# A change to a kernel

A Trainium2 kernel in raw Bass. Each change is traced through the code before it is run; then its result is given, and at the end why.

## The inputs

From the reference program:

~~~python
kernel_name = 'mk_decoder_postln_d2_seqx_r8_8f6f4b'
~~~

The reference program's inputs, by name, type and shape:

~~~text
x: float32 [4, 256, 128]
ctx_512: float32 [4, 256, 64]
L0_attn_W_qkv: float32 [384, 128]
L0_attn_W_out: float32 [128, 128]
L0_xattn_ln1_g: float32 [128]
L0_xattn_ln1_b: float32 [128]
L0_xattn_ln2_g: float32 [128]
L0_xattn_ln2_b: float32 [128]
L0_xattn_a1_wq: float32 [16, 128, 32]
L0_xattn_a1_wk: float32 [16, 128, 32]
L0_xattn_a1_wv: float32 [16, 128, 32]
L0_xattn_a1_li1_w: float32 [512, 128]
L0_xattn_a1_li1_b: float32 [128]
L0_xattn_a1_lnx_g: float32 [128]
L0_xattn_a1_lnx_b: float32 [128]
L0_xattn_a1_lny_g: float32 [128]
L0_xattn_a1_lny_b: float32 [128]
L0_xattn_a1_ln3_g: float32 [128]
L0_xattn_a1_ln3_b: float32 [128]
L0_xattn_a1_li2_w: float32 [128, 512]
L0_xattn_a1_li2_b: float32 [512]
L0_xattn_a1_li3_w: float32 [512, 128]
L0_xattn_a1_li3_b: float32 [128]
L0_xattn_a2_wq: float32 [16, 128, 32]
L0_xattn_a2_wk: float32 [16, 64, 32]
L0_xattn_a2_wv: float32 [16, 64, 32]
L0_xattn_a2_li1_w: float32 [512, 128]
L0_xattn_a2_li1_b: float32 [128]
L0_xattn_a2_lnx_g: float32 [128]
L0_xattn_a2_lnx_b: float32 [128]
L0_xattn_a2_lny_g: float32 [64]
L0_xattn_a2_lny_b: float32 [64]
L0_xattn_a2_ln3_g: float32 [128]
L0_xattn_a2_ln3_b: float32 [128]
L0_xattn_a2_li2_w: float32 [128, 512]
L0_xattn_a2_li2_b: float32 [512]
L0_xattn_a2_li3_w: float32 [512, 128]
L0_xattn_a2_li3_b: float32 [128]
L0_ffn_router_w: float32 [128, 16]
L0_ffn_router_b: float32 [16]
L0_ffn_w1: float32 [16, 128, 256]
L0_ffn_b1: float32 [16, 256]
L0_ffn_w2: float32 [16, 256, 128]
L0_ffn_b2: float32 [16, 128]
L1_attn_W_K: float32 [16, 64, 128]
L1_attn_W_Q: float32 [16, 64, 128]
L1_attn_W_V: float32 [16, 64, 128]
L1_attn_W_O: float32 [128, 1024]
L1_xattn_Wq: float32 [128, 128]
L1_xattn_bq: float32 [128]
L1_xattn_Wk: float32 [64, 128]
L1_xattn_bk: float32 [128]
L1_xattn_Wv: float32 [64, 128]
L1_xattn_bv: float32 [128]
L1_xattn_Wo: float32 [128, 128]
L1_xattn_bo: float32 [128]
L1_ffn_Wr: float32 [128, 8]
L1_ffn_W1: float32 [8, 128, 512]
L1_ffn_b1: float32 [8, 512]
L1_ffn_W2: float32 [8, 512, 128]
L1_ffn_b2: float32 [8, 128]
~~~

## The kernel

This version passes the check below. Parts that the changes do not touch are left out, as marked.

~~~python
import concourse.bass as bass
from concourse import mybir
from contextlib import ExitStack
import numpy as np
fp32 = mybir.dt.float32
bf16 = mybir.dt.bfloat16
f32r = mybir.dt.float32r
u32 = mybir.dt.uint32
ALU = mybir.AluOpType
ACT = mybir.ActivationFunctionType
AX = mybir.AxisListType
P = 128
NB, T, C, CC = 4, 256, 128, 64
TT = T // P
HEADS = 16
EPS = 1e-5
BUCKET = 64
HD0 = C // HEADS
HD = 32
E0, K0, I0 = 16, 4, 256
E1, I1 = 8, 512
CAP = int(T / E1 * 1.25)
SLOT = 64
UNIT = 4
# ... lines 25 to 27 left out
for _n, _w in [("ln1_g", C), ("ln1_b", C), ("ln2_g", C), ("ln2_b", C), ("a1_li1_b", C), ("a1_li3_b", C),
               ("a2_li1_b", C), ("a2_li3_b", C), ("bo", C), ("router_b", E0), ("bv", HEADS * HD)]:
# ... lines 30 to 32 left out
for _n, _w in [("a1_lnx_g", 1), ("a1_lnx_b", 1), ("a1_lny_g", 1), ("a1_lny_b", 1), ("a1_ln3_g", 1), ("a1_ln3_b", 1),
               ("a1_li2_b", 4), ("a2_lnx_g", 1), ("a2_lnx_b", 1), ("a2_lny_g", 1), ("a2_lny_b", 1), ("a2_ln3_g", 1),
               ("a2_ln3_b", 1), ("a2_li2_b", 4), ("ffn0_b1", 2 * E0), ("ffn1_b1", 4 * E1), ("bq", 4), ("bk", 4),
               ("bq_lo", 4), ("bk_lo", 4), ("q_lo", 1), ("k_lo", 1)]:
    COLS[_n] = (sum(w for _, w in COLS.values()), _w)
# ... lines 38 to 44 stand in the diff
    p, f = np.arange(P)[:, None], np.arange(P)[None, :]
    later = (p > f)
    parts = {
        "ident": p == f, "same_head": p // HD0 == f // HD0,
        "head_of": p // HD0 == np.arange(HEADS)[None, :],
        "later_key": np.concatenate([later, np.ones((P, P)), later], 1),
# ... lines 51 to 57 stand in the diff
    r, f = np.arange(P)[:, None] % 64, np.arange(P)[None, :]
    parts = (f // 2 == r, np.where(f // 2 > r, -1e10, 0.0), f == 2 * r, np.where(f == 2 * r + 1, -1e10, 0.0))
    return np.concatenate([np.asarray(x, np.float32) for x in parts], 1)
WEIGHTS = {
    "l0": {"qkv": (C, 3 * C), "wout": (C, C)},
    "a1": {"a1_wq": (C, 512), "a1_wk": (C, 512), "a1_wv": (C, 512), "a1_li1": (P, 512), "a1_li2": (C, 512), "a1_li3": (P, 512)},
    "ctx": {"ctx_wk": (2 * CC, 512), "ctx_wv": (2 * CC, 512)},
    "a2": {"a2_wq": (C, 512), "a2_li1": (P, 512), "a2_li2": (C, 512), "a2_li3": (P, 512)},
    "m0": {"router": (C, E0), "ffn0_b2": (E0, C)},
# ... lines 67 to 74 left out
ATTENTIONS = [
    dict(name="a1", d=32, scale=32 ** -0.5, kind="keep_later", wq="a1_wq", wk="a1_wk", wv="a1_wv", wo="a1_li1", group="a1"),
    dict(name="a2", d=32, scale=32 ** -0.5, kind="full", wq="a2_wq", wk="ctx_wk", wv="ctx_wv", wo="a2_li1", group="a2"),
    dict(name="l1", d=64, scale=1 / 8, kind="causal", wq="l1_wq", wk="l1_wk", wv="l1_wv", wo="l1_wo", group="l1"),
    dict(name="lx", d=32, scale=8 ** -0.5, kind="full", wq="lx_wq", wk="ctx_wk", wv="ctx_wv", wo="lx_wo", group="lx"),
]
A1, A2, L1, LX = range(4)
EXP_AND_LN = "natural_log_exp_and_others"
SHIFT_LAG = 9
TURN_AT, SUMS_AT, INVERT_AT, VALUES_AT, REFINE_AT, DIVIDE_AT = 6, 15, 16, 17, 17, 18
# ... lines 85 to 91 stand in the diff
PAIRS = HEADS // 2
LAG = 3
RING = LAG + 1
TURNED = 4
# ... lines 96 to 106 stand in the diff
    return after_at(NB + b) + 19 if b < 2 else after_at(2 * NB - 1) + 20
def settle_at(b):
    return M0_AT + E0 * (b + 1) + UP_LAG
def causal_in_at(b):
# ... lines 111 to 113 left out
def cross_in_at(b):
    return L1_AT + PAIRS * b + 18 if b < 2 else LX_AT + HEADS * (b - 2) + 26
# ... lines 116 to 119 left out
def head_of(slot):
    if 0 <= slot < STACK_HEADS:
        return slot
    if 0 <= slot - LX_AT < NB * HEADS:
        return STACK_HEADS + slot - LX_AT
    return None
def unit_of(slot, at):
    n = head_of(slot - at)
    return n // UNIT if n is not None and n % UNIT == 0 else None
def stream_of(n):
    return n // HEADS if n < STACK_HEADS else LX * NB + (n - STACK_HEADS) // HEADS
# ... lines 131 to 148 stand in the diff
            + [Side(cross_values_at(b), cross_values(b)) for b in B] + [Side(mix_at(b), mix(b)) for b in B])
def through_slots(front, beside, back):
    for slot in range(FIRST, LAST + 1):
        front(slot)
# ... lines 153 to 155 left out
def decoder(nc, A, out):
    ctx = ExitStack()
    with ctx:
        def sb(name, shape, dt=fp32):
            return ctx.enter_context(nc.sbuf_tensor(name, shape, dt))
        def sem(name):
            return ctx.enter_context(nc.semaphore(name))
        def per_batch(name, shape, n=NB, dt=fp32):
            return [sb(f"{name}{b}", shape, dt) for b in range(n)]
        W = {}
# ... lines 166 to 172 left out
        for n, at in L1_IN_A1.items():
# ... lines 174 to 179 left out
        def const(n):
            return consts[:, CONSTS[n][0]:CONSTS[n][0] + CONSTS[n][1]]
        ident = const("ident")
        pair_of16, later_pair16, first_of16, second_of16 = (sb(n, [P, P], bf16) for n in ("pair_of16", "later_pair16",
                                                                                         "first_of16", "second_of16"))
        X, R, Z, U = (per_batch(n, [P, TT, C]) for n in ("X", "R", "Z", "U"))
        BIASED = per_batch("BIASED", [P, TT, C], 2)
# ... lines 187 to 193 stand in the diff
        OB = sb("OB", [P, 8, T])
        HE = sb("HE", [P, 2048])
        shift_cols = sb("shift_cols", [P, 4, TT, UNIT])
        shift_rows = sb("shift_rows", [P, 4, T], f32r)
        choice = shift_rows[3 * HD:3 * HD + UNIT, :, :]
# ... lines 199 to 202 left out
        sb("arena", [P, 20480 + 16])
        def arena(name, word, shape, dt=fp32):
            return nc.alloc_sbuf_tensor_at(name, shape, dt, offset=arena_at + 4 * word)
        place = [2048 * k for k in range(UNIT_SLOTS)]
        EXP_AT, PART_AT = 12288, 16384
        SQ = [arena(f"stacked_q{k}", place[k], [3 * HD + UNIT, UNIT, T], f32r) for k in range(UNIT_SLOTS)]
        SK = [arena(f"stacked_k{k}", place[k] + 1024, [3 * HD + UNIT, UNIT, T], f32r) for k in range(UNIT_SLOTS)]
        exps = arena("exps", EXP_AT, [P, EXPS, TT, T])
        halves = {n: arena(n, PART_AT + 1024 * k, [P, UNIT, T]) for k, n in enumerate(("q_hi", "q_lo", "k_hi", "k_lo"))}
        mask_parts = OB[:, 0:2, :].rearrange("p a b -> p (a b)")
# ... lines 213 to 226 left out
        def carve(flat, at, *shape):
            size = int(np.prod(shape))
# ... lines 229 to 231 left out
            if len(shape) == 3:
                v = v.rearrange("p (a b c) -> p a b c", b=shape[1], c=shape[2])
            return v
        kept = [carve(VB[k // 4], 1024 + 256 * (k % 4), TT, P) for k in range(EXPS)]
# ... lines 236 to 242 stand in the diff
        HB = [carve(HE, 1024 * k, 4, T) for k in range(2)]
        HX = [carve(HE, 512 * k, 8, SLOT) for k in range(4)]
        shifted0, expd0, combine0 = ([carve(small[b], at, TT, E0) for b in range(NB)] for at in (0, 32, 64))
        onehot0 = [carve(small[b], 96, TT, K0, E0) for b in range(NB)]
        combT = [Z[b][0:E0, :, :].rearrange("p t c -> p (t c)") for b in range(NB)]
# ... lines 248 to 253 left out
        SM = ctx.enter_context(nc.psum_tensor("SM", [P, 512], fp32))
        SO = ctx.enter_context(nc.psum_tensor("SO", [P, 512], fp32))
# ... lines 256 to 258 left out
        bank_filled = {r: [sem(f"{r}_filled{k}") for k in range(len(banks))] for r, banks in RINGS.items()}
        bank_emptied = {r: [sem(f"{r}_emptied{k}") for k in range(len(banks))] for r, banks in RINGS.items()}
        weights_in = {group: sem("in_" + group) for group in WEIGHTS}
        consts_in, mask_parts_in, masks_made, tables_in = (sem(n) for n in ("consts_in", "mask_parts_in", "masks_made",
# ... lines 263 to 269 stand in the diff
        kv_drawn, q_exp, q_normal, context_ready = (per_batch_sem(n) for n in ("kv_drawn", "q_exp", "q_normal",
                                                                               "context_ready"))
        variance_ready, rstd_ready, z_ready, u_ready, bias_ready = (
            per_batch_sem(n) for n in ("variance_ready", "rstd_ready", "z_ready", "u_ready", "bias_ready"))
        logits_shifted, logits_exp, chosen_ready, dispatch_ready, final_ready = (
            per_batch_sem(n) for n in ("logits_shifted", "logits_exp", "chosen_ready", "dispatch_ready", "final_ready"))
        hi_ready, packed_ready = sem("hi_ready"), sem("packed_ready")
        stacked = [sem(f"stacked{k}") for k in range(UNIT_SLOTS)]
        choice_in = sem("choice_in")
# ... lines 279 to 301 left out
        def wait_filled(eng, key):
            ring, k, turn = bank_of(key)
            eng.wait_ge(bank_filled[ring][k], turn + 1)
            return RINGS[ring][k]
        def emptied(key):
            ring, k, _ = bank_of(key)
            return bank_emptied[ring][k], 1
# ... lines 309 to 311 left out
        def wait_weights(eng, *groups):
            for group in groups:
                eng.wait_ge(weights_in[group], 16 * len(WEIGHTS[group]))
        BLOCKS = [(0, 0), (0, 1), (1, 1)]
        CAUSAL_PARTS = [(True, 0, 0, 0, T), (False, 1, T, P, P)]
        with nc.Block() as block:
            @block.tensor
            def _(pe):
                mm = nc.tensor.matmul
                def transposed(key, src, width=C):
                    g = fill(pe, "g", key)
                    for t in range(TT):
                        last = nc.tensor.transpose(g[0:width, t * P:(t + 1) * P], src[:, t, :], ident)
                    last.then_inc(*filled(key))
                def normal_transposed(b, n, src):
                    pe.wait_ge(z_ready[b], n)
# ... lines 328 to 334 stand in the diff
                            .then_inc(*filled(("qkv", b, t)))
# ... lines 336 to 342 stand in the diff
                    mm(g[:, w:2 * w], K0B[b][:, 0, :], V0B[b][:, 0, :], start=True, stop=True)
# ... lines 344 to 356 stand in the diff
                    w = C + HEADS
                    for n in (1, 2, 3):
                        r, t = BUCKET * (n % 2), n // 2
# ... lines 360 to 374 stand in the diff
                def drawn(key, w, src, kr, m):
                    g = fill(pe, "g", key)
                    for k in range(2):
                        c = 2 * m + k
                        last = mm(g[:, k * T:(k + 1) * T], w[kr, c * P:(c + 1) * P], src[kr, :], start=True, stop=True)
                    last.then_inc(*filled(key))
                def drawn_values(key, src, w, kr, t, h=0):
                    g = fill(pe, "g", key)
                    mm(g[:, :], src[kr, t * P:(t + 1) * P], w[kr, h * 512:(h + 1) * 512], start=True, stop=True)\
                        .then_inc(*filled(key))
                def project(s):
# ... lines 386 to 388 left out
                    if a == A2:
                        wait_weights(pe, "ctx")
                        wait_emptied(pe, ("CT", b))
# ... lines 392 to 472 left out
                def causal_in(b):
                    s, full = L1 * NB + b, slice(0, C)
# ... lines 475 to 490 left out
                def cross_in(b):
                    s = LX * NB + b
                    wait_weights(pe, "lx", "ctx")
# ... lines 494 to 504 left out
                def head_products(n):
# ... lines 506 to 510 left out
                    if n < STACK_HEADS:
                        if k == 0:
                            pe.wait_ge(stacked[U_ % UNIT_SLOTS], 96 * (U_ // UNIT_SLOTS + 1))
# ... lines 514 to 524 left out
                def turn_shifts(U_):
                    pe.wait_ge(head_max, UNIT * U_ + UNIT)
# ... lines 527 to 530 left out
                def transposed_products(n):
                    s, U_, k = stream_of(n), n // UNIT, n % UNIT
                    if n == 0:
                        pe.wait_ge(choice_in, 16 * UNIT_SLOTS)
# ... lines 535 to 547 left out
                def unit_sum(U_):
                    n = UNIT * U_
                    g = fill(pe, "unit", ("S", U_))
                    if stream_of(n) // NB == A1:
                        pe.wait_ge(head_exp, n + UNIT)
# ... lines 553 to 556 left out
                    else:
                        pe.wait_ge(kept_ready, n + UNIT)
# ... lines 559 to 562 left out
                def unit_values(U_):
# ... lines 564 to 572 left out
                    if s // NB == A1:
                        pe.wait_ge(kept_ready, n + UNIT)
# ... lines 575 to 577 left out
                    for first, end, kt, q0, w, masked in parts:
                        for k in range(UNIT):
                            slot, h = (n + k) % EXPS, h0 + k
                            src = kept[slot][:, kt, :] if masked else exps[:, slot, kt, q0:q0 + w]
# ... lines 582 to 610 left out
                def pair_scores(i):
                    b, c = divmod(i, PAIRS)
                    if i == 0:
                        pe.wait_ge(masks_made, 4)
                        for j in range(2):
                            wait_emptied(pe, ("up", NB * E0 - 1 - j))
                            wait_emptied(pe, ("down", NB * E0 - 1 - j))
# ... lines 618 to 641 left out
                def pair_values(u):
# ... lines 643 to 650 left out
                    if u == 0:
                        wait_emptied(pe, ("O", STACK_HEADS // UNIT - 1))
# ... lines 653 to 761 left out
            def _(act):
                fn = nc.scalar.activation
                def copied(key, dst, src, scale=1.0):
                    g = wait_filled(act, key)
                    fn(dst, src(g), ACT.Copy, scale=scale).then_inc(*emptied(key))
                def affine(key, dst, g_name, b_name, p=P):
                    g = wait_filled(act, key)
                    fn(dst[0:p, :], g[0:p, 0:T], ACT.Identity, scale=col(g_name, p=p), bias=col(b_name, p=p))\
                        .then_inc(*emptied(key))
                def tokens_turned(b, n):
                    copied(("T", b, n), XN[b][:, :], lambda g: g[:, 0:T])
# ... lines 773 to 784 stand in the diff
                        fn(K0B[b][:, t, :], g[:, C:2 * C], ACT.Exp)
                        fn(V0B[b][:, t, 0:C], g[:, 2 * C:3 * C], ACT.Copy).then_inc(kv_drawn[b], 1)
                    yield 1
# ... lines 788 to 800 stand in the diff
                        .then_inc(*emptied(("T", b, 1)))
                    yield 0
                def project(s):
                    at = ATTENTIONS[s // NB]
                    if s >= 1:
                        for U_ in range(first_unit(s) - 4, first_unit(s)):
                            act.wait_ge(stacked[U_ % UNIT_SLOTS], 96 * (U_ // UNIT_SLOTS + 1))
# ... lines 808 to 813 left out
                def after(s):
# ... lines 815 to 819 left out
                    for m in range(2):
# ... lines 821 to 824 left out
                        last.then_inc(*emptied(("li2", s, m)))
# ... lines 826 to 879 left out
                def shifts_turned(U_):
                    g = wait_filled(act, ("M", U_))
                    fn(shift_rows[0:UNIT, U_ % 4, :], g[0:UNIT, 0:T], ACT.Copy).then_inc(*emptied(("M", U_)))
                def gelu_up(i):
# ... lines 884 to 890 left out
                    last.then_inc(*emptied(("up", i)))
# ... lines 892 to 901 left out
                def sums_drawn(U_):
# ... lines 903 to 906 left out
                    fn(unit_inverse[:, U_ % 2, :], g[:, 0:T], ACT.Ln).then_inc(*emptied(("S", U_)))
                def head_exponential(n):
                    if n >= EXPS:
                        wait_filled(act, ("O", (n - EXPS) // UNIT))
# ... lines 911 to 946 left out
            def _(dve):
                v = nc.vector
                links = [0]
                def link(ins):
                    links[0] += 1
                    ins.then_inc(dve_chain, 1)
                    dve.wait_ge(dve_chain, links[0])
# ... lines 954 to 976 stand in the diff
                def gain_bias(x, g_name, b_name):
                    link(v.tensor_tensor(x[:, :, :], x[:, :, :], over_tiles(row(g_name)), ALU.mult))
                    return v.tensor_tensor(x[:, :, :], x[:, :, :], over_tiles(row(b_name)), ALU.add)
                def residual(key, dst, other):
                    g = wait_filled(dve, key)
                    v.tensor_tensor(dst[:, :, :], g[:, 0:TT * C].rearrange("p (t c) -> p t c", c=C),
                                    other[:, :, :], ALU.add).then_inc(*emptied(key))
                    wait_emptied(dve, key)
                def residual_part(key, b, t, other):
                    g = wait_filled(dve, key)
                    v.tensor_tensor(R[b][:, t, :], g[:, 0:C], other[:, t, :], ALU.add).then_inc(*emptied(key))
                    wait_emptied(dve, key)
                    return measure_part(b, R[b], t)
                def heads(x):
                    return x.rearrange("p (h d) -> p h d", d=HD0)
                def make_masks():
                    dve.wait_ge(mask_parts_in, 16)
# ... lines 994 to 1027 stand in the diff
                    link(v.tensor_reduce(s, heads(flat), axis=AX.X, op=ALU.add))
                    link(v.reciprocal(r, s))
# ... lines 1030 to 1036 stand in the diff
                        tile = g[r0:P, t * (C + HEADS):(t + 1) * (C + HEADS)]
                        s, r = small[b][r0:P, 96:112], small[b][r0:P, 112:128]
                        link(v.tensor_scalar(s, tile[:, C:C + HEADS], 1e-6, None, ALU.max))
                        link(v.reciprocal(r, s))
                        last = v.tensor_tensor(heads(Z[b][r0:P, t, :]), heads(tile[:, 0:C]),
                                               r.unsqueeze(2).to_broadcast([P - r0, HEADS, HD0]), ALU.mult)
# ... lines 1043 to 1061 stand in the diff
                        for m in range(2):
                            yield 2 * n + m
                            g = wait_filled(dve, (side, s, m))
                            dve.wait_ge(hi_ready, 4 * s + 2 * n + m + 1)
                            two_of = slice(2 * m, 2 * m + 2)
                            v.scalar_tensor_tensor(
# ... lines 1068 to 1070 left out
                                op0=ALU.mult, op1=ALU.subtract).then_inc(*emptied((side, s, m)))
                    for t in range(TT):
                        yield 14 + t
                        g = wait_filled(dve, ("v", s, t))
                        v.tensor_copy(values(s, t, 0, 512), g[:, :]).then_inc(*emptied(("v", s, t)))
                def after(s):
# ... lines 1077 to 1083 left out
                    normalise(b, R[b], Z[b]).then_inc(z_ready[b], 1)
# ... lines 1085 to 1090 left out
                    if a == A1:
                        link(normalise(b, R[b], U[b]))
                        yield 16
                        gain_bias(U[b], "ln2_g", "ln2_b").then_inc(u_ready[b], 1)
# ... lines 1095 to 1098 left out
                        normalise(b, U[b], Z[b]).then_inc(z_ready[b], 1)
                    else:
                        normalise(b, R[b], X[b]).then_inc(z_ready[b], 1)
                        yield 18
                        g = wait_filled(dve, ("r0", b))
                        v.tensor_tensor(shifted0[b], g[:, 0:TT * E0].rearrange("p (t e) -> p t e", e=E0),
                                        row("router_b").unsqueeze(1).to_broadcast([P, TT, E0]), ALU.add)\
                            .then_inc(*emptied(("r0", b)))
# ... lines 1107 to 1120 left out
                        last = v.tensor_tensor(onehot[:, t, :, :], const("iota_e")[:, 0:E].unsqueeze(1)
                                               .to_broadcast([P, k, E]),
                                               index8[b][:, t, 0:k].unsqueeze(2).to_broadcast([P, k, E]), ALU.is_equal)
# ... lines 1124 to 1128 left out
                def route(b):
# ... lines 1130 to 1136 left out
                    v.tensor_tensor(combine0[b], shifted0[b], two[b].unsqueeze(2).to_broadcast([P, TT, E0]),
                                    ALU.mult).then_inc(chosen_ready[b], 1)
                    yield 6
                    residual(("b2", b), R[b], X[b])
                def settle(b):
                    wait_emptied(dve, ("down", E0 * b + E0 - 1))
                    measure(b, R[b])
                    yield 1
                    normalise(b, R[b], X[b]).then_inc(z_ready[b], 1)
                def causal_in(b):
                    s = L1 * NB + b
                    for m in range(4):
                        yield m
                        g = wait_filled(dve, ("k", s, m))
                        v.tensor_copy(KC[b % 2][:, 2 * m:2 * m + 2, :].rearrange("p a b -> p (a b)"), g[:, :])\
                            .then_inc(*emptied(("k", s, m)))
                    for t in range(TT):
                        yield 6 + t
                        g = wait_filled(dve, ("v", s, t, 1))
                        v.tensor_copy(values(s, t, 512, 1024), g[:, :]).then_inc(*emptied(("v", s, t, 1)))
                def causal_out(b):
# ... lines 1158 to 1162 left out
                    normalise(b, R[b], X[b]).then_inc(z_ready[b], 1)
                def cross_in(b):
                    s = LX * NB + b
                    for n, (side, packed) in enumerate((("k", LK[b % 2]), ("q", LQ[b % 2]))):
                        for m in range(2):
# ... lines 1168 to 1174 left out
                            last.then_inc(*emptied((side, s, m)))
                def cross_values(b):
                    s = LX * NB + b
                    for t in range(TT):
                        g = wait_filled(dve, ("v", s, t))
                        v.tensor_tensor(values(s, t, 0, 512), g[:, :], row("bv"), ALU.add).then_inc(*emptied(("v", s, t)))
                        yield 1
                def mix(b):
# ... lines 1183 to 1189 left out
                    normalise(b, R[b], X[b]).then_inc(z_ready[b], 1)
                    yield 6
                    g = wait_filled(dve, ("r1", b))
                    v.tensor_copy(shifted1[b], g[:, 0:TT * E1].rearrange("p (t e) -> p t e", e=E1))\
                        .then_inc(*emptied(("r1", b)))
# ... lines 1195 to 1206 left out
                    v.scalar_tensor_tensor(shifted1[b].rearrange("p t e -> p (t e)"), g[:, 0:TT * E1], 1.0,
                                           chosen1[b].rearrange("p t e -> p (t e)"), op0=ALU.add, op1=ALU.mult)\
                        .then_inc(*emptied(("pos", b)))
# ... lines 1210 to 1213 left out
                        last = v.tensor_tensor(PM[:, t, :, :], const("iota_slot").unsqueeze(1).to_broadcast([P, E1, SLOT]),
                                               shifted1[b][:, t, :].unsqueeze(2).to_broadcast([P, E1, SLOT]), ALU.is_equal)
# ... lines 1216 to 1223 left out
                    for m in range(5):
                        if m < 4:
# ... lines 1226 to 1228 left out
                            v.tensor_tensor(HX[m], g.rearrange("p (a s) -> p a s", s=SLOT),
                                            b1.unsqueeze(2).to_broadcast([P, 8, SLOT]), ALU.add)\
                                .then_inc(*emptied(("up1", b, m)))
                        if m >= 1:
                            yield 17 + 2 * m
                            g = wait_filled(dve, ("y", b, m - 1))
                            v.tensor_tensor(YB[:, m - 1, :], g[:, 0:C], W["ffn1_b2"][:, (m - 1) * C:m * C], ALU.add)\
                                .then_inc(*emptied(("y", b, m - 1)))
# ... lines 1237 to 1241 left out
                    normalise(b, R[b], Z[b]).then_inc(final_ready[b], 1)
# ... lines 1243 to 1261 left out
                def divide(U_):
# ... lines 1263 to 1265 left out
                    v.scalar_tensor_tensor(OB[:, 4 * (s % 2) + U_ % 4, :], g, -1.0, unit_inverse[:, U_ % 2, :],
                                           op0=ALU.mult, op1=ALU.mult).then_inc(*emptied(("O", U_)))
                def weighted(i):
                    b, e = divmod(i, E0)
                    g = wait_filled(dve, ("down", i))
                    if e >= 1:
                        wait_emptied(dve, ("down", i - 1))
                    for t in range(TT):
                        last = v.scalar_tensor_tensor(R[b][:, t, :], g[:, t * C:(t + 1) * C], combine0[b][:, t, e:e + 1],
# ... lines 1275 to 1281 stand in the diff
                    i = slot - L1_AT
                    if 0 <= i < NB * PAIRS:
                        pair_maxima(i)
                    if 0 <= i - 1 < NB * PAIRS:
                        pair_inverses(i - 1)
                def back(slot):
                    if unit_of(slot, REFINE_AT) is not None:
                        refine(unit_of(slot, REFINE_AT))
                    if unit_of(slot, DIVIDE_AT) is not None:
# ... lines 1291 to 1294 left out
                    if 0 <= i < NB * PAIRS:
# ... lines 1296 to 1298 left out
                        v.tensor_copy(PT[:, i % TURNED, 0, 0:3 * P], g[:, 0:3 * P]).then_inc(*emptied(("PT", i, 0)))
                through_slots(front, sides(linear, nothing, project, after, route, settle, causal_in, causal_out, cross_in,
                                           cross_values, mix), back)
            @block.gpsimd
            def _(pool):
                v = nc.gpsimd
                norms, links = [0] * NB, [0]
                def link(ins):
# ... lines 1307 to 1332 stand in the diff
                    pool.wait_ge(u_ready[b], a + 1)
                    plus_row(BIASED[b % 2], U[b], ("a1_li1_b", "a2_li1_b")[a]).then_inc(bias_ready[b], 1)
                    yield 2
                    inverse_deviation(b)
                    yield 7
                    link(plus_row(U[b], U[b], ("a1_li3_b", "a2_li3_b")[a]))
                    if a == A2:
                        link(v.tensor_tensor(U[b][:, :, :], U[b][:, :, :], X[b][:, :, :], ALU.add))
                    wait_emptied(pool, ("x", s, 1))
                    v.tensor_tensor(U[b][:, :, :], U[b][:, :, :], R[b][:, :, :], ALU.add).then_inc(bias_ready[b], 1)
# ... lines 1343 to 1353 left out
                def mix(b):
                    pool.wait_ge(z_ready[b], 7)
                    plus_row(BIASED[b % 2], X[b], "bo").then_inc(bias_ready[b], 1)
# ... lines 1357 to 1360 left out
                def keep(n):
                    pool.wait_ge(head_exp, n + 1)
                    if n >= EXPS:
                        wait_filled(pool, ("O", (n - EXPS) // UNIT))
                    both = exps[:, n % EXPS, :, :].rearrange("p t q -> p (t q)").rearrange("p (a q) -> p a q", q=P)[:, 0:4:3, :]
                    v.tensor_tensor(kept[n % EXPS], both, const("later_key")[:, 0:P].unsqueeze(1).to_broadcast([P, TT, P]),
                                    ALU.mult).then_inc(kept_ready, 1)
                def add_key_tiles(n):
                    pool.wait_ge(head_exp, n + 1)
                    wait_filled(pool, ("O" if stream_of(n - EXPS) // NB == A1 else "S", (n - EXPS) // UNIT))
                    if n == STACK_HEADS:
                        wait_filled(pool, ("OC", 4 * NB - 1))
                    v.tensor_tensor(kept[n % EXPS].rearrange("p t q -> p (t q)"), exps[:, n % EXPS, 0, :],
                                    exps[:, n % EXPS, 1, :], ALU.add).then_inc(kept_ready, 1)
# ... lines 1375 to 1395 left out
                def back(slot):
                    if unit_of(slot, INVERT_AT) is not None:
                        check_inverse(unit_of(slot, INVERT_AT))
                through_slots(front, sides(linear, nothing, nothing, after, nothing, settle, nothing, causal_out, nothing, nothing,
                                           mix), back)
            @block.sync
            def _(sp):
                def load_group(group):
# ... lines 1404 to 1419 stand in the diff
                    if U_ % 4 == 0:
                        for m in range(2):
                            wait_emptied(sp, (side, s, m))
                    if U_ >= UNIT_SLOTS:
                        sp.wait_ge(head_scores, UNIT * (U_ - UNIT_SLOTS) + UNIT)
                    k, u = U_ % UNIT_SLOTS, U_ % 4
                    to, parts = {"q": (SQ[k], ("q_hi", "q_hi", "q_lo")), "k": (SK[k], ("k_hi", "k_lo", "k_hi"))}[side]
# ... lines 1427 to 1439 left out
                def after(s):
# ... lines 1441 to 1443 left out
                    if s == NB - 1:
                        yield 15
                        wait_filled(sp, ("li3", s, 1))
                        for n in L1_IN_A1:
                            sp.dma_start(W[n], A[n]).then_inc(weights_in["l1"], 16)
                def place_shifts(U_):
                    wait_emptied(sp, ("M", U_))
                    turned = shift_rows[0:UNIT, U_ % 4, :].bitcast(fp32)
                    if U_ < STACK_HEADS // UNIT:
                        to = SQ[U_ % UNIT_SLOTS][3 * HD:3 * HD + UNIT, :, :].bitcast(fp32)
                        sp.dma_start(to, turned.unsqueeze(1).to_broadcast([UNIT, UNIT, T])).then_inc(shifts_in[U_ % 4], 16)
                    else:
                        to = LQ[stream_of(UNIT * U_) % 2][3 * HD0:P:HD, U_ % 4, :].bitcast(fp32)
                        sp.dma_start(to, turned).then_inc(shifts_in[U_ % 4], 16)
# ... lines 1458 to 1462 left out
                def mix(b):
                    yield 31
                    sp.wait_ge(final_ready[b], 1)
                    sp.dma_start(out[b].rearrange("(t p) c -> p t c", p=P), Z[b][:, :, :]).then_inc(out_stored, 16)
                def front(slot):
                    if unit_of(slot, TURN_AT) is not None:
                        place_shifts(unit_of(slot, TURN_AT))
                    for g in range(PARTS):
                        free = STACK_HEADS - UNIT * (UNIT_SLOTS - g - 1)
                        if slot == free + SHIFT_LAG:
                            sp.wait_ge(head_scores, free)
                            load_experts(0, g)
                        if slot == LX_AT + 8 + 4 * g:
                            wait_filled(sp, ("PT", NB * PAIRS - 1, 1))
                            wait_filled(sp, ("OC", 4 * NB - 1))
# ... lines 1478 to 1480 left out
                sp.wait_ge(out_stored, 16 * NB)
def arranged(x, ctx_512, **w):
# ... lines 1483 to 1497 left out
    A = {"x": x, "xT": x.transpose(0, 2, 1), "ctx": ctx_512, "ctxT": ctx_512.transpose(0, 2, 1),
# ... lines 1499 to 1529 left out
    for n, (at, width) in COLS.items():
# ... lines 1531 to 1535 left out
def kernel(**inputs):
# ... lines 1537 to 1540 left out
    A = {n: nc.dram_tensor("in_" + n, a.shape, mybir.dt.from_np(a.dtype), kind="ExternalInput").ap()
# ... lines 1542 to 1546 left out
~~~

## The check

Each version is built for the chip and then run in the instruction-level simulator with its race detector on. The run must end, and the outputs must be finite and agree with the reference within bounds. A version can fail by a data race, a semaphore race, a deadlock, NaN or inf, wrong values, a read of memory that it has not written, or a refusal by the build. The simulator fills memory that was never written with NaN and refuses most reads of bytes that still belong to an earlier tile.

## Change 1, to the kernel above

~~~diff
--- before.py
+++ after.py
@@ -38,7 +38,7 @@
 NCOLS = sum(w for _, w in COLS.values())
 CONSTS = {}
 for _n, _w in [("ident", P), ("same_head", P), ("head_of", HEADS), ("later_key", 3 * P), ("earlier", P),
-               ("iota_e", E0), ("iota_slot", SLOT), ("minus_half", TT)]:
+               ("iota_e", E0), ("iota_slot", SLOT), ("minus_half", 2 * TT)]:
     CONSTS[_n] = (sum(w for _, w in CONSTS.values()), _w)
 NCONSTS = sum(w for _, w in CONSTS.values())
 def shape_constants():
@@ -51,7 +51,7 @@
         "earlier": p < f,
         "iota_e": np.broadcast_to(np.arange(E0), (P, E0)),
         "iota_slot": np.broadcast_to(np.where(np.arange(SLOT) < CAP, np.arange(SLOT) + 1, -5), (P, SLOT)),
-        "minus_half": np.full((P, TT), -0.5),
+        "minus_half": np.full((P, 2 * TT), -0.5),
     }
     return np.concatenate([np.asarray(parts[n], np.float32) for n in CONSTS], 1)
 def causal_masks():
@@ -85,7 +85,7 @@
 STACK_HEADS = 2 * NB * HEADS
 OUT_AFTER = HEADS - UNIT + DIVIDE_AT + 1
 UNIT_SLOTS = 6
-FIRST = -22
+FIRST = -14
 UP_LAG = 2
 M0_AT = STACK_HEADS + SHIFT_LAG
 L1_AT = M0_AT + NB * E0 + UP_LAG
@@ -96,11 +96,13 @@
 LX_AT = L1_AT + NB * PAIRS
 LAST = LX_AT + HEADS * (NB - 1) + OUT_AFTER + 31
 def linear_at(b):
-    return (FIRST, FIRST + 9, FIRST + 16, 2)[b]
+    return (FIRST, FIRST + 5, 6, 21)[b]
+def context_step(b):
+    return 9 if b else 20
 def enter_at(b):
-    return HEADS * b - 10
+    return HEADS * b - 10 if b else FIRST + 8
 def project_at(s):
-    return HEADS * s - 8
+    return HEADS * s - 8 if s else FIRST + 9
 def after_at(s):
     return HEADS * s + OUT_AFTER
 def route_at(b):
@@ -131,18 +133,19 @@
 def first_unit(s):
     return (s if s < 2 * NB else s - LX * NB + 2 * NB) * HEADS // UNIT
 class Side:
-    def __init__(self, at, steps):
-        self.at, self.steps, self.step = at, steps, 0
+    def __init__(self, at, steps, pace=1):
+        self.at, self.steps, self.pace, self.step = at, steps, pace, 0
     def advance(self, slot):
-        while self.step is not None and self.at + self.step <= slot:
+        while self.step is not None and self.at + self.pace * self.step <= slot:
             self.step = next(self.steps, None)
 def nothing(b):
     return iter(())
 def sides(linear=nothing, enter=nothing, project=nothing, after=nothing, route=nothing, settle=nothing, causal_in=nothing,
           causal_out=nothing, cross_in=nothing, cross_values=nothing, mix=nothing):
     B = range(NB)
-    return ([Side(linear_at(b), linear(b)) for b in B] + [Side(enter_at(b), enter(b)) for b in B]
+    return ([Side(FIRST, linear(0))] + [Side(enter_at(b), enter(b)) for b in B]
             + [Side(project_at(s), project(s)) for s in range(2 * NB)]
+            + [Side(linear_at(b), linear(b), 2) for b in B[1:]]
             + [Side(after_at(s), after(s)) for s in range(2 * NB)] + [Side(route_at(b), route(b)) for b in B]
             + [Side(settle_at(b), settle(b)) for b in B] + [Side(causal_in_at(b), causal_in(b)) for b in B]
             + [Side(causal_out_at(b), causal_out(b)) for b in B] + [Side(cross_in_at(b), cross_in(b)) for b in B]
@@ -187,7 +190,7 @@
         XN, YN = per_batch("XN", [P, T]), per_batch("YN", [P, T], 2)
         CTX, CTXT = per_batch("CTX", [P, TT, CC]), per_batch("CTXT", [P, T])
         stats, moments = per_batch("stats", [P, TT, 6]), per_batch("moments", [P, TT, 2])
-        variance, rstd = per_batch("variance", [P, TT]), per_batch("rstd", [P, TT])
+        variance, rstd = per_batch("variance", [P, 2 * TT]), per_batch("rstd", [P, 2 * TT])
         small = per_batch("small", [P, 256])
         index8 = per_batch("index8_", [P, TT, 8], NB, u32)
         VB = [sb(f"VB{k}", [P, 2048]) for k in range(2)]
@@ -236,7 +239,7 @@
         def values(s, t, lo, hi):
             w = HEADS * ATTENTIONS[s // NB]["d"]
             return VB[s % 2][:, t * w + lo:t * w + hi]
-        work = [HE] + [arena(f"linear{b}", at, [P, 2048]) for b, at in ((1, EXP_AT), (2, EXP_AT + 2048))] + [VB[1]]
+        work = [HE, arena("linear1", EXP_AT, [P, 2048]), HE, HE]
         QS, QN, K0B = ([carve(work[b], 256 * k, TT, C) for b in range(NB)] for k in range(3))
         V0B, CM = [carve(work[b], 768, TT, C + 1) for b in range(NB)], [carve(work[b], 1040, 3, C + HEADS) for b in range(NB)]
         QT, OT = ([carve(work[b], at, T) for b in range(NB)] for at in (1500, 1760))
@@ -263,7 +266,7 @@
                                                                             "tables_in"))
         def per_batch_sem(name):
             return [sem(f"{name}{b}") for b in range(NB)]
-        x_in = per_batch_sem("x_in")
+        turned_in, x_in, ctx_in = (per_batch_sem(n) for n in ("turned_in", "x_in", "ctx_in"))
         out_stored, choice_made = sem("out_stored"), sem("choice_made")
         dve_chain, pool_chain = sem("dve_chain"), sem("pool_chain")
         ones_made, z_zeroed = sem("ones_made"), sem("z_zeroed")
@@ -328,7 +331,7 @@
                     transposed(("T", b, n), src)
                 def linear(b):
                     wait_weights(pe, "l0")
-                    pe.wait_ge(x_in[b], 64)
+                    pe.wait_ge(turned_in[b], 16)
                     for t in range(TT):
                         g = fill(pe, "g", ("qkv", b, t))
                         mm(g[:, 0:3 * C], XN[b][:, t * P:(t + 1) * P], W["qkv"][:, :], start=True, stop=True)\
@@ -336,7 +339,7 @@
                     yield 1
                     for t in range(TT):
                         wait_emptied(pe, ("qkv", b, t))
-                    pe.wait_ge(ones_made, b + 1)
+                    pe.wait_ge(ones_made, 2)
                     g = fill(pe, "g", ("ctx", b))
                     w, half = C + 1, slice(0, BUCKET)
                     mm(g[:, 0:w], K0B[b][half, 0, :], V0B[b][half, 0, :], start=True, stop=True)
@@ -344,13 +347,11 @@
                     mm(g[:, 2 * w:3 * w], K0B[b][:, 0, :], V0B[b][:, 0, :], start=True, stop=False)
                     mm(g[:, 2 * w:3 * w], K0B[b][half, 1, :], V0B[b][half, 1, :], start=False, stop=True)\
                         .then_inc(*filled(("ctx", b)))
-                    yield 3
+                    yield 2
                     pe.wait_ge(consts_in, 16)
                     pe.wait_ge(q_normal[b], 1)
                     transposed(("qT", b), QN[b])
-                    pe.wait_ge(context_ready[b], 1)
-                    transposed(("CT", b), CTX[b], CC)
-                    yield 4
+                    yield 3
                     wait_emptied(pe, ("qT", b))
                     wait_emptied(pe, ("ctx", b))
                     g = fill(pe, "g", ("num", b))
@@ -360,15 +361,19 @@
                         last = mm(g[r:r + BUCKET, t * w:(t + 1) * w], QT[b][:, n * BUCKET:(n + 1) * BUCKET],
                                   CM[b][:, n - 1, :], start=True, stop=True)
                     last.then_inc(*filled(("num", b)))
-                    yield 5
+                    yield 4
                     wait_emptied(pe, ("num", b))
                     transposed(("oT", b), Z[b])
-                    yield 6
+                    yield 5
                     wait_emptied(pe, ("oT", b))
                     g = fill(pe, "g", ("wout", b))
                     for t in range(TT):
                         last = mm(g[:, t * C:(t + 1) * C], OT[b][:, t * P:(t + 1) * P], W["wout"][:, :], start=True, stop=True)
                     last.then_inc(*filled(("wout", b)))
+                    yield context_step(b) + 2
+                    pe.wait_ge(ctx_in[b], 32)
+                    pe.wait_ge(context_ready[b], 1)
+                    transposed(("CT", b), CTX[b], CC)
                 def enter(b):
                     normal_transposed(b, 1, Z[b])
                     yield 0
@@ -773,12 +778,9 @@
                 act.dma_start(W["qkv"][:, :], A["qkv"]).then_inc(weights_in["l0"], 16)
                 act.dma_start(consts[:, :], A["consts"]).then_inc(consts_in, 16)
                 act.dma_start(W["wout"][:, :], A["wout"]).then_inc(weights_in["l0"], 16)
+                nc.scalar.preload_act_table_set(EXP_AND_LN)
                 act.dma_start(cols[:, :], A["cols"]).then_inc(tables_in, 16)
                 act.dma_start(rows[:, :], A["rows"].partition_broadcast(P)).then_inc(tables_in, 16)
-                for n in WEIGHTS["a1"]:
-                    act.dma_start(W[n], A[n]).then_inc(weights_in["a1"], 16)
-                act.dma_start(mask_parts[:, :], A["masks"]).then_inc(mask_parts_in, 16)
-                nc.scalar.preload_act_table_set(EXP_AND_LN)
                 def linear(b):
                     for t in range(TT):
                         g = wait_filled(act, ("qkv", b, t))
@@ -788,13 +790,14 @@
                     for t in range(TT):
                         wait_emptied(act, ("qkv", b, t))
                         fn(QN[b][:, t, :], QS[b][:, t, :], ACT.Exp).then_inc(q_exp[b], 1)
-                    yield 3
+                    yield 2
                     copied(("qT", b), QT[b], lambda g: g[:, 0:T])
+                    yield 4
+                    copied(("oT", b), OT[b], lambda g: g[:, 0:T])
+                    yield context_step(b) + 2
+                    affine(("CT", b), CTXT[b], "a2_lny_g", "a2_lny_b", CC)
+                def enter(b):
                     act.wait_ge(tables_in, 32)
-                    affine(("CT", b), CTXT[b], "a2_lny_g", "a2_lny_b", CC)
-                    yield 5
-                    copied(("oT", b), OT[b], lambda g: g[:, 0:T])
-                def enter(b):
                     g = wait_filled(act, ("T", b, 1))
                     fn(XN[b][:, :], g[:, 0:T], ACT.Identity, scale=col("a1_lnx_g"), bias=col("a1_lnx_b"))
                     fn(YN[b % 2][:, :], g[:, 0:T], ACT.Identity, scale=col("a1_lny_g"), bias=col("a1_lny_b"))\
@@ -954,23 +957,25 @@
                 norms = [0] * NB
                 def measure_part(b, src, t, width=C):
                     return v.bn_stats(stats[b][:, t, :], src[:, t, 0:width])
-                def measured(b, last):
+                def measured(b, last, again=False):
                     norms[b] += 1
                     link(last)
                     for t in range(TT):
                         last = v.bn_aggr(moments[b][:, t, :], stats[b][:, t, :])
                     link(last)
-                    v.tensor_scalar(variance[b][:, :], moments[b][:, :, 1], EPS, None, ALU.add)\
+                    if again:
+                        v.tensor_scalar(variance[b][:, TT:2 * TT], moments[b][:, :, 1], 1 + EPS, EPS * EPS, ALU.mult, ALU.add)
+                    v.tensor_scalar(variance[b][:, 0:TT], moments[b][:, :, 1], EPS, None, ALU.add)\
                         .then_inc(variance_ready[b], 1)
-                def measure(b, src, width=C):
+                def measure(b, src, width=C, again=False):
                     for t in range(TT):
                         last = measure_part(b, src, t, width)
-                    measured(b, last)
-                def normalise(b, src, dst, width=C):
+                    measured(b, last, again)
+                def normalise(b, src, dst, width=C, k=0):
                     dve.wait_ge(rstd_ready[b], norms[b])
                     for t in range(TT):
                         last = v.tensor_scalar(dst[:, t, 0:width], src[:, t, 0:width], moments[b][:, t, 0:1],
-                                               rstd[b][:, t:t + 1], ALU.subtract, ALU.mult)
+                                               rstd[b][:, k + t:k + t + 1], ALU.subtract, ALU.mult)
                     return last
                 def over_tiles(vec):
                     return vec.unsqueeze(1).to_broadcast([P, TT, C])
@@ -994,34 +999,19 @@
                     for k, part in enumerate((pair_of16, later_pair16, first_of16, second_of16)):
                         v.tensor_copy(part[:, :], mask_parts[:, k * P:(k + 1) * P]).then_inc(masks_made, 1)
                 def make_choice():
-                    dve.wait_ge(consts_in, 16)
                     at = CONSTS["ident"][0] + 3 * HD
                     v.tensor_copy(choice, consts[3 * HD:3 * HD + UNIT, at:at + UNIT].unsqueeze(2)
                                   .to_broadcast([UNIT, UNIT, T])).then_inc(choice_made, 1)
                 def linear(b):
-                    dve.wait_ge(x_in[b], 64)
-                    measure(b, CTX[b], CC)
                     for t in range(TT):
                         g = wait_filled(dve, ("qkv", b, t))
-                        dve.wait_ge(kv_drawn[b], t + 1)
                         m = small[b][:, t * HEADS:(t + 1) * HEADS]
                         link(v.tensor_reduce(m, heads(g[:, 0:C]), axis=AX.X, op=ALU.max))
+                        dve.wait_ge(kv_drawn[b], t + 1)
                         v.tensor_tensor(heads(QS[b][:, t, :]), heads(g[:, 0:C]),
                                         m.unsqueeze(2).to_broadcast([P, HEADS, HD0]), ALU.subtract)\
                             .then_inc(*emptied(("qkv", b, t)))
                     yield 1
-                    if b == 0:
-                        make_choice()
-                        dve.wait_ge(tables_in, 32)
-                    g = wait_filled(dve, ("ctx", b))
-                    prod = g[:, 0:3 * (C + 1)].rearrange("p (n c) -> p n c", c=C + 1)
-                    v.tensor_tensor(CM[b][:, :, 0:C], prod[:, :, 0:C],
-                                    const("same_head").unsqueeze(1).to_broadcast([P, 3, C]), ALU.mult)
-                    v.tensor_tensor(CM[b][:, :, C:C + HEADS], prod[:, :, C:C + 1].to_broadcast([P, 3, HEADS]),
-                                    const("head_of").unsqueeze(1).to_broadcast([P, 3, HEADS]), ALU.mult)\
-                        .then_inc(*emptied(("ctx", b)))
-                    normalise(b, CTX[b], CTX[b], CC).then_inc(context_ready[b], 1)
-                    yield 2
                     dve.wait_ge(q_exp[b], TT)
                     flat = QN[b].rearrange("p t c -> p (t c)")
                     s, r = small[b][:, 32:64], small[b][:, 64:96]
@@ -1030,7 +1020,16 @@
                     link(v.tensor_scalar(s, r, HD0 ** -0.5, None, ALU.mult))
                     v.tensor_tensor(heads(flat), heads(flat), s.unsqueeze(2).to_broadcast([P, TT * HEADS, HD0]),
                                     ALU.mult).then_inc(q_normal[b], 1)
-                    yield 4
+                    if b == 0:
+                        dve.wait_ge(consts_in, 16)
+                    g = wait_filled(dve, ("ctx", b))
+                    prod = g[:, 0:3 * (C + 1)].rearrange("p (n c) -> p n c", c=C + 1)
+                    v.tensor_tensor(CM[b][:, :, 0:C], prod[:, :, 0:C],
+                                    const("same_head").unsqueeze(1).to_broadcast([P, 3, C]), ALU.mult)
+                    v.tensor_tensor(CM[b][:, :, C:C + HEADS], prod[:, :, C:C + 1].to_broadcast([P, 3, HEADS]),
+                                    const("head_of").unsqueeze(1).to_broadcast([P, 3, HEADS]), ALU.mult)\
+                        .then_inc(*emptied(("ctx", b)))
+                    yield 3
                     g = wait_filled(dve, ("num", b))
                     dve.wait_ge(z_zeroed, b + 1)
                     for t, r0 in ((0, BUCKET), (1, 0)):
@@ -1043,19 +1042,27 @@
                         if t == 0:
                             link(last)
                     last.then_inc(*emptied(("num", b)))
+                    yield 5
+                    dve.wait_ge(x_in[b], 16)
+                    residual(("wout", b), R[b], X[b])
+                    measure(b, R[b], again=True)
                     yield 6
-                    residual(("wout", b), R[b], X[b])
-                    measure(b, R[b])
-                    yield 7
-                    link(normalise(b, R[b], X[b]))
-                    measure(b, X[b])
-                    yield 8
-                    link(normalise(b, X[b], U[b]))
+                    normalise(b, R[b], X[b])
+                    link(normalise(b, R[b], U[b], k=TT))
+                    if b == 0:
+                        dve.wait_ge(tables_in, 32)
                     gain_bias(U[b], "ln1_g", "ln1_b").then_inc(u_ready[b], 1)
                     dve.wait_ge(u_ready[b], 1)
                     measure(b, U[b])
-                    yield 9
+                    if b == 0:
+                        make_choice()
+                    yield 7
                     normalise(b, U[b], Z[b]).then_inc(z_ready[b], 1)
+                    yield context_step(b)
+                    dve.wait_ge(ctx_in[b], 32)
+                    measure(b, CTX[b], CC)
+                    yield context_step(b) + 1
+                    normalise(b, CTX[b], CTX[b], CC).then_inc(context_ready[b], 1)
                 def project(s):
                     at = ATTENTIONS[s // NB]
                     for n, side in enumerate(("k", "q")):
@@ -1275,7 +1282,7 @@
                                                       R[b][:, t, :], op0=ALU.mult, op1=ALU.add)
                     last.then_inc(*emptied(("down", i)))
                 def front(slot):
-                    if slot == 0:
+                    if slot == 4:
                         make_masks()
                     if head_of(slot) is not None:
                         head_maximum(head_of(slot))
@@ -1307,26 +1314,26 @@
                     links[0] += 1
                     ins.then_inc(pool_chain, 1)
                     pool.wait_ge(pool_chain, links[0])
-                def inverse_deviation(b):
+                def inverse_deviation(b, w=TT):
                     norms[b] += 1
                     pool.wait_ge(variance_ready[b], norms[b])
-                    v.tensor_tensor(rstd[b][:, :], variance[b][:, :], const("minus_half"), ALU.pow)\
+                    v.tensor_tensor(rstd[b][:, 0:w], variance[b][:, 0:w], const("minus_half")[:, 0:w], ALU.pow)\
                         .then_inc(rstd_ready[b], 1)
                 def plus_row(dst, src, name):
                     pool.wait_ge(tables_in, 32)
                     return v.tensor_tensor(dst[:, :, :], src[:, :, :], row(name).unsqueeze(1).to_broadcast([P, TT, C]),
                                            ALU.add)
+                for b in range(2):
+                    v.memset(V0B[b][:, :, C:C + 1], 1.0).then_inc(ones_made, 1)
                 for b in range(NB):
-                    v.memset(V0B[b][:, :, C:C + 1], 1.0).then_inc(ones_made, 1)
                     v.memset(Z[b][0:BUCKET, 0, :], 0.0).then_inc(z_zeroed, 1)
                 pool.wait_ge(consts_in, 16)
                 def linear(b):
-                    inverse_deviation(b)
+                    yield 5
+                    inverse_deviation(b, 2 * TT)
                     yield 6
                     inverse_deviation(b)
-                    yield 7
-                    inverse_deviation(b)
-                    yield 8
+                    yield context_step(b)
                     inverse_deviation(b)
                 def after(s):
                     a, b = divmod(s, NB)
@@ -1404,16 +1411,20 @@
                     for n in WEIGHTS[group]:
                         if n not in L1_IN_A1:
                             sp.dma_start(W[n][0:A[n].shape[0], :], A[n]).then_inc(weights_in[group], 16)
+                for b in range(2):
+                    sp.dma_start(XN[b][:, :], A["xT"][b]).then_inc(turned_in[b], 16)
+                    sp.dma_start(X[b][:, :, :], A["x"][b].rearrange("(t p) c -> p t c", p=P)).then_inc(x_in[b], 16)
+                load_group("a1")
+                sp.dma_start(mask_parts[:, :], A["masks"]).then_inc(mask_parts_in, 16)
+                for b in (2, 3):
+                    sp.dma_start(XN[b][:, :], A["xT"][b]).then_inc(turned_in[b], 16)
+                    sp.dma_start(X[b][:, :, :], A["x"][b].rearrange("(t p) c -> p t c", p=P)).then_inc(x_in[b], 16)
                 for b in range(NB):
-                    sp.dma_start(XN[b][:, :], A["xT"][b]).then_inc(x_in[b], 16)
-                    sp.dma_start(CTX[b][:, :, :], A["ctx"][b].rearrange("(t p) c -> p t c", p=P)).then_inc(x_in[b], 16)
-                    sp.dma_start(X[b][:, :, :], A["x"][b].rearrange("(t p) c -> p t c", p=P)).then_inc(x_in[b], 16)
-                    sp.dma_start(CTXT[b][CC:P, :], A["ctxT"][b]).then_inc(x_in[b], 16)
-                    if b == 1:
-                        sp.wait_ge(choice_made, 1)
-                        for k in range(UNIT_SLOTS):
-                            sp.dma_start(SK[k][3 * HD:3 * HD + UNIT, :, :].bitcast(fp32), choice.bitcast(fp32))\
-                                .then_inc(choice_in, 16)
+                    sp.dma_start(CTX[b][:, :, :], A["ctx"][b].rearrange("(t p) c -> p t c", p=P)).then_inc(ctx_in[b], 16)
+                    sp.dma_start(CTXT[b][CC:P, :], A["ctxT"][b]).then_inc(ctx_in[b], 16)
+                sp.wait_ge(choice_made, 1)
+                for k in range(UNIT_SLOTS):
+                    sp.dma_start(SK[k][3 * HD:3 * HD + UNIT, :, :].bitcast(fp32), choice.bitcast(fp32)).then_inc(choice_in, 16)
                 for group in ("ctx", "a2"):
                     load_group(group)
                 def stack(s, side, U_):
~~~

### Trace

1. The hunks in diff order.
 - `minus_half` widens from 2 to 4 columns.
 - FIRST becomes -14, and the start slots of `linear`, `enter` and `project(0)` move. `Side` gains `pace`, and linear 1..3 run at pace 2.
 - `variance` and `rstd` widen to 4 columns.
 - `work` becomes HE, arena `linear1`, HE, HE.
 - `x_in` splits into `turned_in`, `x_in` and `ctx_in`.
 - PE `linear`: new waits, and CT goes last.
 - ACT: a1 weight and mask loads leave its queue, `tables_in` moves to `enter`, CT goes last.
 - DVE: `again`, `k`, the `kv_drawn` wait moves, and `linear` is reordered with one fewer norm.
 - `make_masks` moves to slot 4.
 - Pool: `inverse_deviation` gets a width, and there are two ones memsets.
 - SP: load order.

2. Constants and widths. CONSTS and `parts` both say 2 * TT = 4 columns, so offsets agree. `const("minus_half")[:, 0:w]` with w = 2 or 4 stays inside. Growth is 8 bytes for consts and 64 bytes for variance and rstd. SBUF operands of 4 columns are legal for Pool.

3. Is the doubled normalisation correct? With v the variance of R, one norm leaves v/(v+e), and the second divides by sqrt(v/(v+e)+e). The product is (v(1+e)+e²)^-0.5. `1 + EPS, EPS * EPS, ALU.mult, ALU.add` gives exactly that. The mean after the first norm is zero, so U takes moments of R with `k=TT`. Values agree.

4. Norm counts. DVE measures R (1), U (2), CTX (3). Pool inverts at steps 5, 6 and `context_step`: 1 with w=4, then 2 and 3 with w=2. For b=0 these run at slots -9, -8 and 6; `after(0)` starts at 16-4+18+1 = 31. For b=3 the last measure is at 21+18 = 39 and its `after` is at 79. Each variance rewrite follows `dve.wait_ge(rstd_ready[b], norms[b])`, and each rstd rewrite follows the next `variance_ready`. The high variance columns precede the incrementing instruction on the same strict-FIFO queue. No gap is left.

5. Does HE hold two batches at once? Linear 0 uses HE through step 5, slot -9. Linear 2 starts at 6 and its step 5 is at 16. Linear 3 starts at 21 and its step 5 is at 31.
 - K0B, QN, QT and OT rewrites by ACT follow a fill from the later batch's PE work. PE has by then completed the earlier batch's matmuls, since matmuls complete in program order.
 - QS is rewritten by DVE only after `kv_drawn[b]`, which ACT raises after its earlier exps.
 - CM ends at 1472, before QT at 1500; OT ends at 2016.
 - V0B occupies 768..1025, and its ones columns 896 and 1025 are not copied over, so two memsets serve all four batches. `ones_made` reaches 2 before any ctx matmul.
 - HB also lies in HE. The lines that write it are left out, so no conflict with the slot 31 `after` can be shown.

6. `linear1` at EXP_AT. Its steps 0..5 run at -9, -7, -5, -3, -1, 1. The exps of head 0 follow transposed products, whose lag is SHIFT_LAG = 9, so the last OT read at slot 1 is earlier on PE, and ACT waits on a later PE fill. This closes.

7. DMA waits. XN: one DMA, `turned_in` 16, waited by PE. X: `x_in` 16, waited by DVE before the residual. CTX and CTXT: 32 in `ctx_in`, waited by DVE and by PE, and only the full total is used. `load_group("a1")` adds 16 per name, as `wait_weights` counts. `choice_made` comes from DVE at slot -8, whose waits need only `consts_in` and `tables_in`, both issued by ACT at its start. The SP wait therefore clears before stacking. `mask_parts` lies in OB, and `make_masks` at slot 4 precedes `divide(0)` near slot 18 on DVE.

8. Deadlock by order in linear 0? PE step 1 needs `emptied(qkv)` from DVE step 0; step 2 needs `q_normal`, which DVE raises before waiting on ctx; step 3 needs qT and ctx emptied; CT at slot 8 needs `context_ready` from slot 7. z_ready for 0..3 comes at slots -7, 5, 20, 35, with enters at -6, 6, 22, 38. Every wait points back.

9. Removed or moved waits. ACT's `tables_in` wait in `enter(0)` at -6 precedes the affine CT at slot 8. DVE's `consts_in` wait precedes `same_head` and `make_choice`. Another moved one is `dve.wait_ge(kv_drawn[b], t + 1)`. It stood before `link(v.tensor_reduce(m, heads(g[:, 0:C]) ...))` and now stands after it.

10. What does that wait separate? PE writes `g[:, 0:3 * C]`: 384 fp32 words, one bank. On `filled(qkv, b, t)` two engines are released. ACT runs `fn(K0B..., g[:, C:2 * C], ACT.Exp)` and `fn(V0B..., g[:, 2 * C:3 * C], ACT.Copy).then_inc(kv_drawn[b], 1)`. DVE runs the reduce over `g[:, 0:C]`. Before the change, DVE began only after ACT's second read. Now for b=0, t=0 both are released by the same increment, and nothing orders the reduce against the two ACT reads. All three cover 128 partitions of one bank.

11. Do disjoint columns save it, both being reads? The Trainium skill's page on PSUM says a collision is by bank and quadrant, that a ScalarE read with a VectorE read raises PSUM_COLLISION, disjoint columns included, and that colliding readers mostly get wrong data. The tensor_tensor is still behind `kv_drawn`, but the reduce is not. The pattern recurs for all eight (b, t). Elsewhere, in `project`, DVE still waits for `hi_ready` before its read.

12. Weighing. Arithmetic, counts, HE reuse and DMA waits close. The unordered pair is ACT's reads of the qkv bank against DVE's `tensor_reduce`, met at the first tile of linear 0. The uncertainty is whether the detector counts two reads as a bank conflict. The forecast is a PSUM bank conflict.

Verdict before the run: it fails with a data race (chance of passing: 40 in 100).

### Result

The version failed with a data race.

~~~text
PsumBankConflict: PSUM bank conflict (core 0): Activation READ(G0) and the earlier DVE READ(G0) both use PSUM bank 4, partitions 0-31, and nothing orders them: the earlier instruction is DVE instruction #1 and engine Activation is only synchronized with DVE instructions through #0.
Prior Instruction I-7653 : DVE TensorReduce wait:S[g_filled0]>=1 out=[dt.float32@small0_set:[[256, 128], [1, 16]]] in=[dt.float32@G0_set:[[512, 128], [8, 16], [1, 8]]] op=AluOpType.max axis=AxisListType.X  update:S[dve_chain]++1
Current Instruction I-5702 : ACT Activation wait:S[g_filled0]>=1 out=[dt.float32@HE_set+512:[[2048, 128], [1, 128]]] in=[dt.float32@G0_set+128:[[512, 128], [1, 128]], 0, 1, 0] func=ActivationFunctionType.Exp 
~~~

## Trying a fix

Steps 9 to 12 found it: I-7653 is the moved-ahead `tensor_reduce`, I-5702 ACT's `K0B` exponential, both released by `g_filled0` onto bank 4, partitions 0-31. The repair is to put `kv_drawn` before the reduce again, ordering it after both ACT reads of the tile.

~~~diff
--- before.py
+++ after.py
@@ -1007,6 +1007,6 @@
                         g = wait_filled(dve, ("qkv", b, t))
                         m = small[b][:, t * HEADS:(t + 1) * HEADS]
+                        dve.wait_ge(kv_drawn[b], t + 1)
                         link(v.tensor_reduce(m, heads(g[:, 0:C]), axis=AX.X, op=ALU.max))
-                        dve.wait_ge(kv_drawn[b], t + 1)
                         v.tensor_tensor(heads(QS[b][:, t, :]), heads(g[:, 0:C]),
                                         m.unsqueeze(2).to_broadcast([P, HEADS, HD0]), ALU.subtract)\
~~~

ACT raises `kv_drawn[b]` on its second read of each tile, and that read waits only for the PE fill, so the restored order closes all eight tiles without a cycle. No count or space total changes. The remaining risk is a fault that the early stop hid, most likely in the reuse of `HE` by three batches or in the new slot order, part of which rests on left-out lines. Chance of passing: 80 in 100.

The patched version passed the check.

The run confirms that restoring the order clears the conflict and that nothing in the rest of change 1 fails the check. The patch cures the fault: the reduce follows both ACT reads of its tile. It gives up the one overlap that the moved wait sought, DVE's reduce beside those reads, and keeps the rest of the change. The printed code shows no other place to mend.

## Why change 1 failed

The deciding rule counts a PSUM conflict by bank and partitions, whatever the columns, reads included; it comes from the message, and the Trainium skill's PSUM page agrees. Before the change, the wait on ACT's last read protected the reduce.

A chip would be harmed if the reads overlap: that page measured this pairing of engines raising PSUM_COLLISION, with mostly wrong data for the readers. No run of this kernel on a chip is shown.

The trace in hindsight. Steps 9 to 11 decided it, and the patched version, which restores only that order, passes.

Step 7 is false in "whose waits need only `consts_in` and `tables_in`": before `make_choice()` DVE also waits for `x_in[0]`, the `wout` fill and `rstd_ready[0]`, among others. The conclusion survives, since SP issues the `XN[0]`, `X[0]` and `XN[1]` loads before `sp.wait_ge(choice_made, 1)`.

Step 6 leans on left-out lines for when exps are first written; step 5 declares its left-out HB lines. The pass bears both out as far as the check sees. The first result settles step 12's doubt: the checker counts two reads as a conflict.

To carry over. When a change moves a semaphore wait past an instruction that accesses PSUM, check which other engine accesses the same bank and 32-partition quadrant with nothing left to order the two. Two reads there by ScalarE and VectorE need an order even at disjoint columns.
